# A change to a kernel

A Trainium2 kernel in raw Bass. Each change is traced through the code before it is run; then its result is given, and at the end why.

## The inputs

From the reference program:

~~~python
kernel_name = 'mk_gps_d2_gnn_r16_07cff4'
~~~

The reference program's inputs, by name, type and shape:

~~~text
x: float32 [3125, 256]
src: int32 [50000]
dst: int32 [50000]
L0_gnn_weight: float32 [256, 256]
L0_gnn_attn_l: float32 [4, 64]
L0_gnn_attn_r: float32 [4, 64]
L0_mix_w_qkv: float32 [768, 256, 5]
L0_mix_bn_gamma: float32 [768]
L0_mix_bn_beta: float32 [768]
L0_mix_w_dw: float32 [768, 1, 5]
L0_mix_w_pw: float32 [768, 32, 1]
L0_mix_w_res: float32 [256, 512, 1]
L0_mix_b_res: float32 [256]
L0_ffn_W_gat: float32 [256, 16]
L0_ffn_att_src: float32 [4, 4]
L0_ffn_att_dst: float32 [4, 4]
L0_ffn_b_gat: float32 [16]
L0_ffn_ln_gamma: float32 [16]
L0_ffn_ln_beta: float32 [16]
L0_ffn_W1: float32 [4, 256, 512]
L0_ffn_b1: float32 [4, 512]
L0_ffn_W2: float32 [4, 512, 256]
L0_ffn_b2: float32 [4, 256]
L0_ffn_edge_index: int32 [2, 65536]
L1_gnn_W_w: float32 [256, 256]
L1_gnn_W_b: float32 [256]
L1_gnn_a: float32 [256]
L1_mix_Wq: float32 [256, 256]
L1_mix_bq: float32 [256]
L1_mix_Wk: float32 [256, 256]
L1_mix_bk: float32 [256]
L1_mix_Wv: float32 [256, 256]
L1_mix_bv: float32 [256]
L1_mix_Wo: float32 [256, 256]
L1_mix_bo: float32 [256]
L1_mix_W1: float32 [256, 1024]
L1_mix_b1: float32 [1024]
L1_mix_W2: float32 [1024, 256]
L1_mix_b2: float32 [256]
L1_mix_ln1_g: float32 [256]
L1_mix_ln1_b: float32 [256]
L1_mix_ln2_g: float32 [256]
L1_mix_ln2_b: float32 [256]
L1_ffn_Wr: float32 [256, 8]
L1_ffn_W1s: float32 [256, 1024]
L1_ffn_b1s: float32 [1024]
L1_ffn_W2s: float32 [1024, 256]
L1_ffn_b2s: float32 [256]
L1_ffn_W1p: float32 [8, 256, 1024]
L1_ffn_b1p: float32 [8, 1024]
L1_ffn_W2p: float32 [8, 1024, 256]
L1_ffn_b2p: float32 [8, 256]
~~~

## The kernel

This version passes the check below. Parts that the changes do not touch are left out, as marked.

~~~python
import math
import numpy as np
import concourse.bass as bass
from concourse import mybir
from contextlib import ExitStack
FP32 = mybir.dt.float32
FP16 = mybir.dt.float16
BF16 = mybir.dt.bfloat16
I32 = mybir.dt.int32
ALU = mybir.AluOpType
ACT = mybir.ActivationFunctionType
AX = mybir.AxisListType
N = 3125
P = 125
NT = N // P
D = 256
K2 = D // 128
CH = 4 * P
NCH = N // CH
# ... lines 20 to 24 left out
KB = 32
COLS0 = 512
COLS1 = 400
BC = 16
class Net:
    def __init__(self, nc, io):
        self.nc, self.io = nc, io
        self.keep = ExitStack()
        self.scope = self.keep
        self.sems = []
    def sem(self, name):
        self.sems.append(self.nc.alloc_semaphore(name))
        return self.sems[-1]
    def sb(self, name, shape, dt=FP32):
        return self.scope.enter_context(self.nc.sbuf_tensor(name, shape, dt))
    def dram(self, name, shape, dt=FP32):
        return self.nc.dram_tensor(name, shape, dt).ap()
class Stage:
    def __init__(self, m):
        self.m = m
# ... lines 45 to 55 left out
    def __init__(self, m, name, size):
        self.all = m.sb(name, [128, size])
        self.used = 0
    def take(self, name, shape):
        lo, size = self.used, math.prod(shape[1:])
        self.used += size
        piece = self.all[:shape[0], lo:lo + size]
        return piece if len(shape) == 2 else piece.rearrange("p (a b) -> p a b", a=shape[1])
class Loads:
    def __init__(self, m, name):
        self.sem, self.all = m.sem(name), 0
# ... lines 67 to 76 left out
def chunks(eng, body):
    with eng.Fori(0, NCH) as c:
        body(c, 4)
    body(NCH, 1)
# ... lines 81 to 91 left out
    m.X = m.sb("X", [P, NT * D])
    m.ident = m.sb("ident", [128, 128])
    m.ps = [m.keep.enter_context(nc.psum_tensor(f"bank{i}", [128, 512], FP32)) for i in range(8)]
# ... lines 95 to 98 left out
        def _(sp):
            sp.dma_start(m.X[:, :].rearrange("p (t d) -> p t d", d=D),
                         m.io["x"].rearrange("(t p) d -> p t d", p=P)).then_inc(loaded, 16)
            sp.wait_ge(loaded, 16)
        @block.gpsimd
        def _(pool):
            pool.memset(m.ident[:, :], 0.0)
            pool.drain()
            pool.affine_select(out=m.ident[:, :], in_=m.ident[:, :], compare_op=ALU.not_equal, fill=1.0,
                               base=0, pattern=[[-1, 128]], channel_multiplier=1)
            pool.drain()
LAG = 3
def turn_tiles(m, block, tag, ready, first=None, product=None):
    turned, moved = m.sem(tag + "_turned"), m.sem(tag + "_moved")
# ... lines 113 to 136 left out
        def body(t, j):
            act.wait_ge(turned, t + 1)
            act.copy(xt[:, :, at(t, P)],
                     m.ps[j][:, 0:K2 * P].rearrange("p (k n) -> p k n", k=K2)).then_inc(moved, 1)
# ... lines 141 to 162 left out
    def __init__(self, m, tag, ROW):
        self.m, self.ROW = m, ROW
        self.w = m.sb(tag + "_w", [128, K2, ROW])
        self.loads, self.stored = Loads(m, tag + "_loaded"), Loads(m, tag + "_stored")
        self.w_ready, self.made, self.kept = m.sem(tag + "_w_ready"), m.sem(tag + "_made"), m.sem(tag + "_kept")
# ... lines 168 to 208 left out
                def _(sp):
                    product.load(sp)
                    product.store(sp)
# ... lines 212 to 215 left out
class Gnn0Nodes(NodeProduct):
    H, C = 4, 64
# ... lines 218 to 224 left out
    def load(self, sp):
        io = self.m.io
        self.loads(sp, self.w[:, :, 0:D], io["L0_gnn_weight"].rearrange("(k p) d -> p k d", p=128))
        for i, name in enumerate(("L0_gnn_attn_r", "L0_gnn_attn_l")):
            self.loads(sp, self.att[:, i, :], io[name].rearrange("h c -> (h c)").partition_broadcast(128))
    def store(self, sp):
        m, H = self.m, self.H
# ... lines 232 to 239 left out
        w, att, prod, H = self.w, self.att, self.prod, self.H
# ... lines 241 to 252 left out
class Gnn0Edges:
    H, C = 4, 64
    def __init__(self, m):
        H, C = self.H, self.C
        self.m = m
        self.idx = m.sb("g0_idx", [P, 2, NT], I32)
        self.near = m.sb("g0_near", [P, NT, D + H])
# ... lines 260 to 263 left out
        self.loads, self.rows = Loads(m, "g0_idx_loaded"), Loads(m, "g0_rows")
        self.e_ready, self.e_exp = m.sem("g0_e_ready"), m.sem("g0_e_exp")
    def load(self, sp):
        self.loads(sp, self.idx[:, 0, :], self.m.io["first_dst"])
        self.loads(sp, self.idx[:, 1, :], self.m.io["first_src"])
# ... lines 269 to 291 left out
        m, H, C, e, tot, near, mix = self.m, self.H, self.C, self.e, self.tot, self.near, self.mix
# ... lines 293 to 371 left out
    nc, io = m.nc, m.io
# ... lines 373 to 383 left out
        def _(sp):
            edges.load(sp)
            loads(sp, wq[:, :, :], io["w_qkv_t"].rearrange("(k p) o -> p k o", p=128))
            loads(sp, gb[:, 0, :], io["L0_mix_bn_gamma_cols"])
            loads(sp, gb[:, 1, :], io["L0_mix_bn_beta_cols"])
        @block.gpsimd
        def _(pool):
            edges.gather(pool)
# ... lines 392 to 404 left out
            def body(c, nt):
                for o in range(OC):
                    dve.wait_ge(copied, c * OC + o + 1 + OC)
                    dve.bn_stats(st[:, o, at(c, 6)], m.QT[:, bass.ds(c * CH + o * N, nt * P)])
# ... lines 409 to 428 left out
            def body(c, nt):
                for o in range(OC):
                    act.wait_ge(made, c * OC + o + 1)
                    act.copy(m.QT[:, bass.ds(c * CH + o * N, nt * P)], m.ps[o][:, 0:nt * P]).then_inc(copied, 1)
# ... lines 433 to 450 left out
    nc, io = m.nc, m.io
    G = 4
# ... lines 453 to 490 left out
        def _(pool):
            pool.memset(pw[:, :, :], 0.0).then_inc(zeroed, 1)
# ... lines 493 to 651 left out
class Edges:
    def __init__(self, m, tag, cols):
        self.tag, self.cols = tag, cols
        self.key = m.sb(tag + "_key", [128, cols])
        self.other = m.sb(tag + "_other", [128, cols], I32)
        self.start = m.dram(tag + "_start", [KEYS + 1], I32)
# ... lines 658 to 665 left out
    last = dve.scalar_tensor_tensor(r, q, -float(cols), pos, ALU.mult, ALU.add)
# ... lines 667 to 694 left out
            pool.affine_select(out=m.neg16[:, :], in_=m.neg16[:, :], compare_op=ALU.is_gt, fill=-1.0,
                               base=0, pattern=[[1, 128]], channel_multiplier=-1)
            pool.tensor_copy(m.ident16[:, :], m.ident[:, :])
            pool.drain()
# ... lines 699 to 705 stand in the diff
        self.ki = m.sb(tag + "_ki", [128, cols], I32)
# ... lines 707 to 713 stand in the diff
        self.tot = m.sb(tag + "_tot", [128, KB])
        self.start = m.sb(tag + "_start_sb", [128, KB])
        self.start_i = m.sb(tag + "_start_i", [128, KB], I32)
        self.rsum = m.sb(tag + "_rsum", [128, 1])
        self.pick = m.sb(tag + "_pick", [128, BC, KB])
        self.far = m.sb(tag + "_far", [128, 8, cols], FP16)
        self.sq, self.sr, self.nsr = (m.sb(tag + x, [128, KB]) for x in ("_sq", "_sr", "_nsr"))
# ... lines 721 to 731 left out
        self.hi = [halves[:, i * 1024:i * 1024 + 512].rearrange("p (t b) -> p t b", b=KB) for i in range(2)]
        self.lo = [halves[:, i * 1024 + 512:(i + 1) * 1024].rearrange("p (t b) -> p t b", b=KB) for i in range(2)]
# ... lines 734 to 777 left out
    def vector(self, dve):
        self.vector_setup(dve)
        tiles(dve, self.nb, 4, lambda t, j: self.vector_count(dve, t, j))
        dve.wait_ge(self.used1, self.nb + 2)
# ... lines 782 to 786 left out
        def body(t, j):
            self.vector_choose(dve, t, j)
            self.vector_split(dve, t + 2, j)
            self.vector_hots(dve, t + 3, (t - j % 4) * 8 + 16 * ((j % 4 + 3) // 2 + 1), j + 3)
# ... lines 791 to 800 left out
    def vector_setup(self, dve):
        ed, cols = self.ed, self.cols
        twice = lambda x: x.unsqueeze(2).broadcast_to((128, cols, 2))
        dve.sem_inc(self.used1, 2)
        dve.sem_inc(self.picked, 2)
        dve.sem_inc(self.used4, 4)
# ... lines 807 to 847 left out
        before = self.H3[:, at(t, BC), :]
# ... lines 849 to 859 left out
        cols = self.cols
# ... lines 861 to 889 left out
    def vector_finish(self, dve):
        m, ed, cols = self.m, self.ed, self.cols
        moved, marks = 2 * self.nb + 4, 2 * self.nb + 8
# ... lines 893 to 912 left out
    def tensor(self, pe):
        m, nb = self.m, self.nb
# ... lines 915 to 923 left out
        def body(t, j):
            for g in range(4):
                ahead = (g + 3) // 4
                self.tensor_same(pe, t + ahead, (g + 3) % 4, j + ahead)
                self.tensor_rank(pe, t, g, j)
# ... lines 929 to 932 left out
        for near, far, blocks, first in ((m.ps[6], m.ps[7], nb, 0), (m.ps[0], m.ps[1], 2, nb)):
            near, far = near[:, 0:self.cols], far[:, 0:self.cols]
# ... lines 935 to 989 left out
    def scalar(self, act):
        act.sem_inc(self.kept1, 2)
        act.sem_inc(self.masked, 4)
        act.sem_inc(self.ranked, 4)
        tiles(act, self.nb, 4, lambda t, j: self.scalar_count(act, t, j))
        act.wait_ge(self.totaled, 1)
        act.copy(self.tot[:, :], self.m.ps[7][:, 0:KB]).then_inc(self.tot_kept, 1)
# ... lines 997 to 1001 left out
    def scalar_count(self, act, t, j):
        act.wait_ge(self.used1, t + 3)
        act.copy(self.H[:, bass.ds(t * (BC * KB) + KB, BC * KB)], self.m.ps[j % 2][:, :]).then_inc(self.kept1, 1)
# ... lines 1005 to 1009 left out
    def scalar_move(self, act, t, u, bias):
        for h in range(2):
            act.wait_ge(self.used4, t * 2 + h + 3)
            for c in range(4):
# ... lines 1014 to 1024 stand in the diff
            @block.vector
            def _(dve):
                s.vector(dve)
            @block.tensor
            def _(pe):
                s.tensor(pe)
            @block.scalar
            def _(act):
                s.scalar(act)
def nodes_of(table, lo=0):
    return table[lo:lo + N].rearrange("(t p) -> p t", p=P)
class Spread:
    def __init__(self, m, tag, ed, H):
        self.H = H
# ... lines 1039 to 1041 left out
        self.lo = m.sb(tag + "_lo", [P, NT])
        self.hi = m.sb(tag + "_hi", [P, NT])
        self.has = m.sb(tag + "_has", [P, NT])
class SpreadLogits:
    def __init__(self, m, tag, ed, sp_, table, logits):
        H, cols = sp_.H, ed.cols
        self.m, self.ed, self.sp_, self.table, self.logits = m, ed, sp_, table, logits
# ... lines 1049 to 1054 left out
        self.first = m.sb(tag + "_first", [128, 1])
        self.own = m.sb(tag + "_own", [128, H])
        self.loads, self.rows, self.back = (Loads(m, tag + x) for x in ("_bounds_loaded", "_rows_placed", "_raw_loaded"))
        self.zeroed, self.cleared, self.idx_ready, self.own_sem = (
            m.sem(tag + x) for x in ("_zeroed", "_cleared", "_idx_ready", "_own"))
    def bounds(self, sp):
        with self.m.nc.allow_non_contiguous_dma(reason="one word per node"):
            self.loads(sp, self.lo_i[:, :], nodes_of(self.ed.start))
            self.loads(sp, self.hi_i[:, :], nodes_of(self.ed.start, 1))
    def sync(self, sp):
        sp.wait_ge(self.zeroed, 1)
        sp.dma_start(self.placed.rearrange("(p t) h -> p (t h)", p=128), self.zero[:, :]).then_inc(self.cleared, 16)
        sp.wait_ge(self.rows.sem, 16 * NT)
        self.back(sp, self.raw, self.placed.rearrange("(p t) h -> p t h", p=128))
    def gpsimd(self, pool):
        pool.memset(self.zero[:, :], 0.0).then_inc(self.zeroed, 1)
        pool.wait_ge(self.idx_ready, 1)
        pool.indirect_dma_start(out=self.own[:, :], out_offset=None, in_=self.table,
                                in_offset=bass.IndirectOffsetOnAxis(ap=self.first_i[:, :], axis=0)
                                ).then_inc(self.own_sem, 16)
        pool.wait_ge(self.cleared, 16)
        for t in range(NT):
            pool.indirect_dma_start(out=self.placed,
                                    out_offset=bass.IndirectOffsetOnAxis(ap=self.dst_i[:, t:t + 1], axis=0),
                                    in_=self.logits[:, t, :], in_offset=None,
                                    bounds_check=128 * self.ed.cols - 1, oob_is_err=False).then_inc(self.rows.sem, 16)
    def positions(self, dve):
        sp_, ed, cols, first, dst = self.sp_, self.ed, self.ed.cols, self.first, self.dst
        E = 128 * cols
# ... lines 1084 to 1101 left out
    def spread(self, dve):
        sp_ = self.sp_
        dve.wait_ge(self.back.sem, 16)
# ... lines 1105 to 1109 left out
def spread_logits(m, tag, ed, sp_, table, logits, beside=lambda block: None):
# ... lines 1111 to 1115 left out
            def _(sp):
                s.bounds(sp)
                s.sync(sp)
            @block.gpsimd
            def _(pool):
                s.gpsimd(pool)
            @block.vector
            def _(dve):
                s.positions(dve)
                s.spread(dve)
def carry_rows(m, tag, ed, H, F, last, table, beside=None):
    nc, cols = m.nc, ed.cols
    W = H * F + 2 * H
    with Stage(m):
# ... lines 1130 to 1138 left out
        dg_ready, wide, a_ready, expd, wt_ready, turned, back, summed, row_ready, stored = (
            m.sem(tag + x) for x in ("_dg_ready", "_wide", "_a_ready", "_expd", "_wt_ready", "_turned",
                                     "_back", "_summed", "_row_ready", "_stored"))
        with nc.Block() as block:
            @block.vector
            def _(dve):
# ... lines 1145 to 1170 left out
                dve.drain().then_inc(back, 1)
# ... lines 1172 to 1179 left out
            def _(act):
                act.wait_ge(a_ready, 1)
                act.activation(wt[:, :, :], a[:, :, :], ACT.Exp).then_inc(expd, 1)
            @block.tensor
            def _(pe):
# ... lines 1185 to 1192 left out
                pe.wait_ge(back, 1)
# ... lines 1194 to 1198 left out
            @block.sync
            def _(sp):
                if beside is not None:
                    beside(sp)
# ... lines 1203 to 1209 stand in the diff
    GT = 5
    with Stage(m):
        end = m.sb(tag + "_end", [P, NT])
        part = m.sb(tag + "_part", [P, NT])
# ... lines 1214 to 1222 left out
        rows = [m.sem(f"{tag}_rows{i}") for i in range(2)]
        node_sem = m.sem(tag + "_node_sem")
        with nc.Block() as block:
            @block.gpsimd
            def _(pool):
# ... lines 1228 to 1230 left out
                for t in range(NT):
# ... lines 1232 to 1234 left out
                    for dst, table, idx in ((ends[i], result, end_i), (carried[i], carry, part_i)):
                        pool.indirect_dma_start(out=dst[:, t % GT, :], out_offset=None, in_=table,
                                                in_offset=bass.IndirectOffsetOnAxis(ap=idx[:, t:t + 1], axis=0)
                                                ).then_inc(rows[i], 16)
            @block.vector
            def _(dve):
# ... lines 1241 to 1247 left out
                for g in range(NT // GT):
# ... lines 1249 to 1252 left out
                    dve.wait_ge(rows[g % 2], 32 * GT * (g // 2 + 1))
# ... lines 1254 to 1283 left out
                    for j in range(GT):
                        for h in range(H):
# ... lines 1286 to 1289 left out
                            dve.scalar_tensor_tensor(den[:, t, h:h + 1], rc[:, j, d], wc[:, j, h:h + 1],
                                                     den[:, t, h:h + 1], ALU.mult, ALU.add)
                    if own_e is not None:
                        dve.drain()
                        for j in range(GT):
                            for h in range(H):
                                f, t = slice(h * F, (h + 1) * F), g * GT + j
                                dve.scalar_tensor_tensor(agg[:, t, f], own_f[:, t, f], ws[:, j, h:h + 1], agg[:, t, f],
# ... lines 1298 to 1320 stand in the diff
        super().__init__(m, "gn", self.H * self.F + 2 * self.H)
        HF, H = self.H * self.F, self.H
        m.gat_src = m.dram("gat_src", [N, HF + H])
        m.gat_dst = m.dram("gat_dst", [N, H])
        self.hg = hg
        self.att = m.sb("gn_att", [128, 2, HF])
        self.prod = m.sb("gn_prod", [128, 2, K2, HF])
    def load(self, sp):
        io, HF = self.m.io, self.H * self.F
        self.loads(sp, self.w[:, :, 0:HF], io["L0_ffn_W_gat"].rearrange("(k p) d -> p k d", p=128))
        for i, name in enumerate(("L0_ffn_att_src", "L0_ffn_att_dst")):
            self.loads(sp, self.att[:, i, :], io[name].rearrange("h c -> (h c)").partition_broadcast(128))
    def store(self, sp):
        m = self.m
        for t in range(0, NT, 5):
            ts = slice(t, t + 5)
            sp.wait_ge(self.kept, t + 5 + 4)
            self.stored(sp, m.gat_src.rearrange("(t p) c -> p t c", p=P)[:, ts, :], self.hg[:, ts, 0:20])
            self.stored(sp, m.gat_dst.rearrange("(t p) c -> p t c", p=P)[:, ts, :], self.hg[:, ts, 20:24])
        sp.wait_ge(self.stored.sem, self.stored.all)
    def prepare(self, dve):
        w, H, HF = self.w, self.H, self.H * self.F
# ... lines 1343 to 1347 left out
        for i in range(2):
            for k in range(K2):
                dve.tensor_reduce(w[:, k, HF + H * i:HF + H * (i + 1)],
                                  self.prod[:, i, k, :].rearrange("p (h c) -> p h c", h=H), AX.X, ALU.add)
# ... lines 1352 to 1358 stand in the diff
    nb = cols // BC
    m.agg0 = m.sb("agg0", [P, NT, HF])
# ... lines 1361 to 1408 stand in the diff
            e_ready, e_exp = m.sem("ge_e_ready"), m.sem("ge_e_exp")
            with nc.Block() as block:
                @block.vector
                def _(dve):
                    e = spread.ke
# ... lines 1414 to 1440 left out
                    dve.sem_inc(e_ready, 1)
                @block.scalar
                def _(act):
                    act.wait_ge(e_ready, 1)
                    act.activation(spread.ke[:, :, :], spread.ke[:, :, :], ACT.Exp)
                    act.activation(dec[:, :, :], dec[:, :, :], ACT.Exp)
                    act.drain().then_inc(e_exp, 1)
                @block.sync
                def _(sp):
                    sp.wait_ge(e_ready, 2)
# ... lines 1451 to 1459 stand in the diff
                dve.tensor_scalar(den[:, :, :], den[:, :, :], 1e-16, None, ALU.add)
                dve.drain()
                dve.reciprocal(den[:, :, :], den[:, :, :])
                dve.drain()
                for h in range(H):
                    f = m.agg0[:, :, h * F:(h + 1) * F]
                    dve.tensor_tensor(f, f, den[:, :, h].unsqueeze(2).broadcast_to((P, NT, F)), ALU.mult)
# ... lines 1467 to 1483 left out
def gates0(m):
    nc, io = m.nc, m.io
    H, E, C = 4, 4, 16
    m.gate0 = m.sb("gate0", [P, NT, E])
# ... lines 1488 to 1500 left out
            def _(sp):
                for i, name in enumerate(("L0_ffn_b_gat", "L0_ffn_ln_gamma", "L0_ffn_ln_beta")):
                    loads(sp, par[:, i, :], io[name].partition_broadcast(P))
            @block.gpsimd
            def _(pool):
                pool.memset(low[:, :, :], 1.0)
                pool.drain()
                pool.affine_select(out=low[:, :, :], in_=low[:, :, :], compare_op=ALU.is_gt, fill=0.0,
                                   base=0, pattern=[[1, E], [-1, E]], channel_multiplier=0)
                pool.drain().then_inc(low_ready, 1)
# ... lines 1511 to 1551 left out
            def _(act):
                act.wait_ge(var_ready, 1)
                act.sqrt(var[:, :], var[:, :]).then_inc(std_ready, 1)
                act.wait_ge(s_ready, 1)
                act.activation(s[:, :, :], s[:, :, :], ACT.Exp).then_inc(s_exp, 1)
class ExpertWeights:
    def __init__(self, m, tag, F, ring, place=None):
        FC, self.ring = F // 128, ring
        place = place or m.sb
        self.w1 = [place(f"{tag}_w1_{i}", [128, K2, F]) for i in range(ring)]
        self.w2 = [place(f"{tag}_w2_{i}", [128, FC, D]) for i in range(ring)]
        self.b1 = [place(f"{tag}_b1_{i}", [128, FC]) for i in range(ring)]
        self.b2 = [place(f"{tag}_b2_{i}", [P, D]) for i in range(ring)]
        self.arrived = [m.sem(f"{tag}_arrived{i}") for i in range(ring)]
        self.landed = [0] * ring
    def load(self, sp, e, w1, b1, w2, b2):
        i = e % self.ring
        self.landed[i] += 64
        sp.dma_start(self.w1[i][:, :, :], w1.rearrange("(k p) f -> p k f", p=128)).then_inc(self.arrived[i], 16)
# ... lines 1571 to 1618 stand in the diff
    full = min(hi, NCH)
    per_expert = 4 * (full - lo) + (hi - full)
    with Stage(m):
        hT = m.sb(tag + "_hT", [128, FC, CH])
        y = [m.sb(f"{tag}_y{i}", [P, D]) for i in range(2)]
        landed = {}
        up, acted, down, added, read = (m.sem(f"{tag}_{x}") for x in ("up", "acted", "down", "added", "read"))
        def some_chunks(eng, body):
            with eng.Fori(0, full - lo) as c:
                body(c, 4)
            if hi > NCH:
                body(NCH - lo, 1)
        with nc.Block() as block:
            if beside is not None:
                @block.gpsimd
                def _(pool):
                    beside(pool)
            if load is not None:
                @block.sync
                def _(sp):
                    for e in range(len(gates)):
                        if e >= w.ring:
                            sp.wait_ge(added, (e - w.ring + 1) * per_expert + 2)
# ... lines 1642 to 1644 left out
            def _(pe):
                for e in range(len(gates)):
                    i = (first + e) % w.ring
                    pe.wait_ge(w.arrived[i], landed.get(e, w.landed[i]))
                    def body(c, nt):
                        for f in range(FC):
                            pe.wait_ge(acted, (e * (hi - lo) + c) * FC + f + 1)
# ... lines 1652 to 1655 left out
                            last.then_inc(up, 1)
                        pe.wait_ge(acted, (e * (hi - lo) + c) * FC + FC + 4)
                        for j in range(nt):
# ... lines 1659 to 1663 left out
                            last.then_inc(down, 1)
                    some_chunks(pe, body)
            @block.scalar
            def _(act):
                act.sem_inc(acted, 4)
                for e in range(len(gates)):
                    i = (first + e) % w.ring
                    def body(c, nt):
                        act.wait_ge(read, e * per_expert + c * 4 + 1)
                        for f in range(FC):
                            act.wait_ge(up, (e * (hi - lo) + c) * FC + f + 1)
                            act.activation(hT[:, f, 0:nt * P], m.ps[f % 4][:, 0:nt * P], ACT.Gelu,
                                           bias=w.b1[i][:, f:f + 1]).then_inc(acted, 1)
                    some_chunks(act, body)
            @block.vector
            def _(dve):
                dve.sem_inc(added, 2)
                dve.sem_inc(read, 1)
                for e, gate in enumerate(gates):
                    i = (first + e) % w.ring
                    def body(c, nt):
                        dve.drain()
                        for j in range(nt):
                            x = m.X[:, bass.ds(c * (4 * D) + (lo * 4 + j) * D, D)]
                            dve.wait_ge(down, e * per_expert + c * 4 + j + 1)
# ... lines 1689 to 1701 left out
TS = 256
class Routes:
    def __init__(self, m, tag, E):
        self.tag, self.E = tag, E
# ... lines 1706 to 1713 left out
        self.rows = m.sb(self.tag + "_rows", [128, self.tiles], I32)
# ... lines 1715 to 1717 left out
def find_routes(m, r, sel, gate):
    nc, E, tag, TL = m.nc, r.E, r.tag, r.tiles
    TOP = float(1 << 15)
    with Stage(m):
        count, before, pos, pick = (m.sb(tag + x, [128, NT, E]) for x in ("_count", "_before", "_pos", "_pick"))
# ... lines 1723 to 1729 left out
            def _(pool):
                pool.iota(line[:, :], [[1, 1]], base=0, channel_multiplier=1,
                          allow_small_or_imprecise_dtypes=True).then_inc(lined, 1)
            @block.tensor
            def _(pe):
                s = sel.rearrange("p t e -> p (t e)")
                pe.matmul(m.ps[0][:, 0:NT * E], m.low[:P, :], s, start=True, stop=True)
                pe.matmul(m.ps[1][:, 0:NT * E], m.ones[:P, 0:128], s, start=True, stop=True).then_inc(counted, 1)
# ... lines 1738 to 1795 left out
def routed_experts(m, r, packed, F):
    nc, tag, TL = m.nc, r.tag, r.tiles
    FC, S = F // 128, TS // 128
    O2, OB1, OB2 = K2 * F, K2 * F + FC * D, K2 * F + FC * D + FC
    assert TL % 2 == 0
    with Stage(m):
        w = [m.sb(f"{tag}_w{i}", [128, OB2 + D]) for i in range(2)]
        w1 = [x[:, 0:O2].rearrange("p (k f) -> p k f", k=K2) for x in w]
        w2 = [x[:, O2:OB1].rearrange("p (f d) -> p f d", d=D) for x in w]
        xs = [m.sb(f"{tag}_xs{i}", [128, S, D]) for i in range(2)]
        xT = [m.sb(f"{tag}_xT{i}", [128, K2, TS]) for i in range(2)]
        hT = [m.sb(f"{tag}_hT{i}", [128, FC, TS]) for i in range(2)]
# ... lines 1808 to 1810 left out
        turned, x_ready, up, acted, down, y_read, y_made = (
            m.sem(f"{tag}_{x}") for x in ("turned", "x_ready", "up", "acted", "down", "y_read", "y_made"))
# ... lines 1813 to 1886 left out
                def take(i, j):
                    dve.wait_ge(turned, i + 1)
                    dve.tensor_copy(xT[j][:, :, :], m.ps[6][:, :].rearrange("p (k c) -> p k c", k=K2)).then_inc(x_ready, 1)
# ... lines 1890 to 1900 left out
class Combine:
    R = 8
    def __init__(self, m, r):
        self.m, self.r = m, r
        self.near = [m.sb(f"{r.tag}_near{j}", [P, 2, D]) for j in range(self.R)]
        self.rows = [m.sem(f"{r.tag}_rows{j}") for j in range(self.R)]
        self.free = m.sem(r.tag + "_free")
# ... lines 1908 to 1929 left out
class Gnn1Nodes(NodeProduct):
    H, F = 2, 128
# ... lines 1932 to 1936 left out
        self.bias = m.sb("h1_bias", [128, self.ROW])
# ... lines 1938 to 1942 left out
        io, F = self.m.io, self.F
# ... lines 1944 to 1951 left out
        def body(t, j):
            sp.wait_ge(self.kept, t + 5)
            sp.dma_start(m.wh_dram[t * P:(t + 1) * P, :], self.row[j][:, 0:D + self.H]).then_inc(self.row_stored[j], 16)
# ... lines 1955 to 1960 left out
        w, bias, att, prod, H = self.w, self.bias, self.att, self.prod, self.H
# ... lines 1962 to 1990 left out
def gnn1_edges_mix1(m, ed):
    nc, io = m.nc, m.io
    H, F, cols = 2, 128, ed.cols
    HF, W = D, D + 2 * H
    with Stage(m):
        spread = Spread(m, "he", ed, H)
        result = m.dram("he_result", [128 * cols, W])
        carry = m.dram("he_carry", [128, W + 1])
        last = m.sb("he_last", [128, W])
# ... lines 2000 to 2005 left out
        agg = m.sb("he_agg", [P, NT, HF])
        den = m.sb("he_den", [P, NT, H])
# ... lines 2008 to 2013 left out
            def _(sp):
                sp.dma_start(own[:, :, :], m.wh_dram.rearrange("(t p) c -> p t c", p=P)[:, :, 0:HF]).then_inc(own_loaded, 16)
# ... lines 2016 to 2037 left out
        self.w1 = m.sb("m1_w1", [128, K2, FF])
        self.w2 = m.sb("m1_w2", [128, FF // 128, D])
        self.bq = m.sb("m1_bq", [128, K2])
        self.b1 = m.sb("m1_b1", [128, FF // 128])
# ... lines 2042 to 2045 left out
    nc, io = m.nc, m.io
# ... lines 2047 to 2144 left out
            def _(act):
                def body(t, j):
                    act.wait_ge(kexp, 2 * t + 1)
                    act.activation(k_low[j][:, :], k_low[j][:, :], ACT.Exp).then_inc(kexp, 1)
                tiles(act, NT, 2, body)
def sums_and_mix1(m, x, ed, spread, result, last):
    nc = m.nc
    H, F, cols = 2, 128, ed.cols
    HF, W = D, D + 2 * H
    FC = FF // 128
    nb = cols // BC
    R = 4
# ... lines 2157 to 2165 left out
        hT = m.sb("m1_hT", [128, FC, CH])
# ... lines 2167 to 2174 left out
        rows, stored = ([m.sem(f"he_{k}{i}") for i in range(R)] for k in ("rows", "stored"))
# ... lines 2176 to 2195 left out
                def body(t, j):
                    sp.wait_ge(summed, t + 1)
                    sp.sem_inc(m.spare, 1)
                    sp.dma_start(result.rearrange("(p t) w -> p t w", p=128)[:, at(t, BC), :], buf[j][:, :, :]
                                 ).then_inc(stored[j], 16)
# ... lines 2201 to 2244 left out
                act.sem_inc(S["acted"], 4)
# ... lines 2246 to 2433 left out
def gates1(m, load_next):
    nc, io = m.nc, m.io
    E = 8
# ... lines 2437 to 2448 left out
            def _(sp):
                loads(sp, wr[:, :, :], io["L1_ffn_Wr"].rearrange("(k p) e -> p k e", p=128))
                load_next(sp)
            @block.gpsimd
            def _(pool):
                pool.memset(low[:, :, :], 1.0)
                pool.drain()
                pool.affine_select(out=low[:, :, :], in_=low[:, :, :], compare_op=ALU.is_gt, fill=0.0,
                                   base=0, pattern=[[1, E], [-1, E]], channel_multiplier=0)
                pool.drain().then_inc(low_ready, 1)
# ... lines 2459 to 2461 left out
                def body(t, j):
                    for k in range(K2):
                        x = pe.matmul(m.ps[0][:P, t * E:(t + 1) * E], m.XT[:, bass.ds(t * P + k * N, P)], wr[:, k, :],
                                      start=k == 0, stop=k == K2 - 1)
                    x.then_inc(made, 1)
# ... lines 2467 to 2494 left out
            def _(act):
                act.wait_ge(s_ready, 1)
                act.activation(s[:, :, :], s[:, :, :], ACT.Exp).then_inc(s_exp, 1)
def store(m):
    out_stored = m.sem("out_stored")
    with m.nc.Block() as block:
        @block.sync
        def _(sp):
            sp.dma_start(m.io["out"].rearrange("(t p) d -> p t d", p=P),
                         m.X[:, :].rearrange("p (t d) -> p t d", d=D)).then_inc(out_stored, 16)
            sp.wait_ge(out_stored, 16)
def program(nc, io, stop=99):
    m = Net(nc, io)
    with m.keep:
        constants(m)
        sort_constants(m)
        m.scratch = m.sb("XN", [128, NT * D])
        m.XN = m.scratch[:P, :]
        ed1 = Edges(m, "s1", COLS1)
        m.XT = m.sb("XT", [128, K2 * N])
        routes = Routes(m, "x1", 8)
        with Stage(m):
# ... lines 2517 to 2522 stand in the diff
                mix0_log(m)
                with Stage(m):
                    m.QT = m.sb("QT", [128, OC * N])
                    with Stage(m):
                        mix0_qkv(m, Gnn0Edges(m))
                    mix0_attention(m, routes)
            if stop >= 3:
                m.hg = m.sb("hg", [P, NT, 24])
# ... lines 2531 to 2564 stand in the diff
                with Stage(m):
                    layer_norm(m, "ln2", Gnn1Nodes(m, m.s_logits))
                gnn1_edges_mix1(m, ed1)
        if stop >= 5:
            layer_norm(m, "ln3")
            with Stage(m):
# ... lines 2571 to 2579 left out
                def beside(pool):
                    scatter_nodes(m, routes, pool, placed.sem)
                    pool.wait_ge(placed.sem, placed.all)
# ... lines 2583 to 2596 left out
def pack_experts(W1, b1, W2, b2):
    E, _, F = W1.shape
    by_line = lambda w: w.reshape(E, -1, 128, w.shape[-1]).transpose(0, 2, 1, 3).reshape(E, 128, -1)
    parts = [by_line(W1), by_line(W2), by_line(b1[:, :, None]), np.repeat(b2[:, None, :], 128, axis=1)]
    return np.ascontiguousarray(np.concatenate(parts, axis=2).reshape(E * 128, -1))
# ... lines 2602 to 2613 left out
    cols = lambda v: np.ascontiguousarray(v.reshape(-1, 128).T)
# ... lines 2615 to 2622 left out
def kernel(**inputs):
# ... lines 2624 to 2627 left out
    io = {k: nc.dram_tensor("in_" + k, a.shape, mybir.dt.from_np(a.dtype), kind="ExternalInput").ap()
          for k, a in arrays.items()}
    io["out"] = nc.dram_tensor("out", (N, D), FP32, kind="ExternalOutput").ap()
# ... lines 2631 to 2633 left out
~~~

## The check

Each version is built for the chip and then run in the instruction-level simulator with its race detector on. The run must end, and the outputs must be finite and agree with the reference within bounds. A version can fail by a data race, a semaphore race, a deadlock, NaN or inf, wrong values, a read of memory that it has not written, or a refusal by the build. The simulator fills memory that was never written with NaN and refuses most reads of bytes that still belong to an earlier tile. The race detector takes semaphore waits and drains, with what follows from them, as order. Queue order serves between TensorE's matmuls and transposes, except in the row-tile case below; on another engine it does not order a compute instruction's write after an earlier compute instruction's read, whatever the distance. It also counts as data races, when nothing orders them, two engines on one PSUM bank and 32-partition quadrant, reads included; two matmuls from different row tiles of one tiling mode into one bank and quadrant; and two Pool instructions in which different Q7 cores both read or both write the same 16 partitions, the cores being counted from each operand's start partition. A wait on an engine's compute instruction covers its earlier compute instructions. Most reads of SBUF or PSUM bytes last written under another tensor's name are refused, padding included.

## Change 1, to the kernel above

~~~diff
--- before.py
+++ after.py
@@ -699,7 +699,7 @@
 class Sort:
     MID = 1562.0
     SPLIT = 3221225472.0
-    def __init__(self, m, ed, key_in, other_in, line_in, arena=None):
+    def __init__(self, m, ed, key_in, other_in, line_in):
         self.m, self.ed, self.key_in, self.other_in, self.line_in = m, ed, key_in, other_in, line_in
         cols, tag = ed.cols, ed.tag
         self.cols, self.nb = cols, cols // BC
@@ -707,7 +707,7 @@
         self.a2 = m.sb(tag + "_a2", [128, cols, 2], FP16)
         self.b2 = m.sb(tag + "_b2", [128, cols, 2], FP16)
         self.val2 = m.sb(tag + "_val2", [128, cols, 2], FP16)
-        self.H = arena.all if arena is not None else m.sb(tag + "_H", [128, (cols + 1) * KB])
+        self.H = m.sb(tag + "_H", [128, (cols + 1) * KB])
         self.H3 = self.H[:, 0:(cols + 1) * KB].rearrange("p (t b) -> p t b", b=KB)
         self.ob = [m.sb(f"{tag}_ob{i}", [128, BC, KB], BF16) for i in range(4)]
         self.tmp = m.sb(tag + "_tmp", [128, 1024])
@@ -1014,11 +1014,10 @@
                 last = act.activation(self.far[:, 4 * h + c, :], self.m.row16[:, 0:self.cols], ACT.Sign,
                                       bias=bias[:, bass.ds(u * BC + 8 * h + 4 + c, 1)])
             last.then_inc(self.far4, 1)
-def sort_edges(m, ed, key_in, other_in, line_in, beside=lambda block: None, arena=None):
+def sort_edges(m, ed, key_in, other_in, line_in):
     with Stage(m):
-        s = Sort(m, ed, key_in, other_in, line_in, arena)
+        s = Sort(m, ed, key_in, other_in, line_in)
         with m.nc.Block() as block:
-            beside(block)
             @block.sync
             def _(sp):
                 s.sync(sp)
@@ -1203,7 +1202,7 @@
                 sp.wait_ge(row_ready, 1)
                 sp.dma_start(table, row[:, :]).then_inc(stored, 16)
                 sp.wait_ge(stored, 16)
-def merge_nodes(m, tag, ed, sp_, H, F, result, carry, agg, den, own_e=None, own_f=None, early=None, first=0):
+def merge_nodes(m, tag, ed, sp_, H, F, result, carry, agg, den, own_e=None, own_f=None):
     nc, cols = m.nc, ed.cols
     HF = H * F
     W = HF + 2 * H
@@ -1298,23 +1297,13 @@
                                                          ALU.mult, ALU.add)
                         dve.tensor_tensor(den[:, ts, :], den[:, ts, :], ws[:, :, :], ALU.add)
                     dve.drain().then_inc(free, 1)
-            if early is not None:
-                @block.tensor
-                def _(pe):
-                    early.tensor(pe, 0, first, NCH + 1)
-                    early.tensor(pe, 1, 0, NCH + 1)
             @block.scalar
             def _(act):
-                parts = [(0, first, first + 1), (0, first + 1, first + 2), (0, first + 2, NCH + 1), (1, 0, 1), (1, 1, 2)]
                 for g in range(NT // GT):
-                    if early is not None:
-                        early.scalar(act, *parts[g])
                     act.wait_ge(exps, g + 1)
                     for x in (we, wc) + ((ws,) if own_e is not None else ()):
                         last = act.activation(x[:, :, :], x[:, :, :], ACT.Exp)
                     act.drain().then_inc(expd, 1)
-                if early is not None:
-                    early.scalar(act, 1, 2, NCH + 1)
 class GatNodes(NodeProduct):
     H, F = 4, 4
     def __init__(self, m, hg):
@@ -1352,7 +1341,7 @@
         dve.drain().then_inc(self.w_ready, 1)
     def rows(self, t):
         return self.hg[:, t, :]
-def gat_edges(m, ed, next_edges, next_lists, w, near, early, load_early, arena):
+def gat_edges(m, ed, ex, near, arena):
     nc, io = m.nc, m.io
     H, F, cols = 4, 4, ed.cols
     HF, W = H * F, H * F + 2 * H
@@ -1361,48 +1350,53 @@
     with Stage(m):
         last = m.sb("ge_last", [128, W])
         G = near[:, :].rearrange("p (t f) -> p t f", f=HF + H)
-        AHEAD = 4
-        rows = [m.sem(f"ge_rows{i}") for i in range(AHEAD)]
-        def beside(block):
-            @block.gpsimd
-            def _(pool):
-                for c in range(cols):
-                    if c >= AHEAD:
-                        pool.wait_ge(rows[c % AHEAD], 16 * (c // AHEAD))
-                    pool.indirect_dma_start(out=G[:, c, :], out_offset=None, in_=m.gat_src,
-                                            in_offset=bass.IndirectOffsetOnAxis(ap=ed.other[:, c:c + 1], axis=0)
-                                            ).then_inc(rows[c % AHEAD], 16)
-                for i in range(AHEAD):
-                    pool.wait_ge(rows[i], 16 * (cols // AHEAD))
-        sort_edges(m, next_edges, *next_lists, beside, arena)
-        with nc.Block() as block:
-            @block.sync
-            def _(sp):
-                load_early(sp, 1)
         spread = Spread(m, "ge", ed, H)
         own_e = m.sb("ge_own_e", [P, NT, H])
         den = m.sb("ge_den", [P, NT, H])
         dst_logits = m.sb("ge_dst_logits", [P, NT, H])
         result = m.dram("ge_result", [128 * cols, W])
         carry = m.dram("ge_carry", [128, W + 1])
-        with nc.Block() as block:
-            @block.vector
-            def _(dve):
-                dve.tensor_copy(dst_logits[:, :, :], m.hg[:, :, 20:24])
-                dve.tensor_tensor(own_e[:, :, :], m.hg[:, :, 16:20], m.hg[:, :, 20:24], ALU.add)
-                dve.drain()
-                dve.scalar_tensor_tensor(own_e[:, :, :], own_e[:, :, :], 0.2, own_e[:, :, :], ALU.mult, ALU.max)
-        early = early()
         r_stored = m.sem("ge_r_stored")
-        FIRST = 3
-        def beside_spread(block):
-            @block.tensor
-            def _(pe):
-                early.tensor(pe, 0, 0, FIRST)
-            @block.scalar
-            def _(act):
-                early.scalar(act, 0, 0, FIRST)
-        spread_logits(m, "gs", ed, spread, m.gat_dst, dst_logits, beside_spread)
+        with Stage(m):
+            s = SpreadLogits(m, "gs", ed, spread, m.gat_dst, dst_logits)
+            rows = [m.sem(f"ge_rows{i}") for i in range(2)]
+            logits_ready = m.sem("ge_logits_ready")
+            with nc.Block() as block:
+                @block.sync
+                def _(sp):
+                    s.bounds(sp)
+                    ex.load(sp)
+                    s.sync(sp)
+                    ex.store(sp)
+                @block.gpsimd
+                def _(pool):
+                    pool.wait_ge(logits_ready, 1)
+                    s.gpsimd(pool)
+                    for t in range(nb):
+                        for c in range(t * BC, (t + 1) * BC):
+                            pool.indirect_dma_start(out=G[:, c, :], out_offset=None, in_=m.gat_src,
+                                                    in_offset=bass.IndirectOffsetOnAxis(ap=ed.other[:, c:c + 1], axis=0)
+                                                    ).then_inc(rows[t % 2], 16)
+                        pool.wait_ge(rows[t % 2], 16 * BC * (t // 2 + 1))
+                @block.vector
+                def _(dve):
+                    dve.tensor_copy(dst_logits[:, :, :], m.hg[:, :, 20:24])
+                    dve.tensor_tensor(own_e[:, :, :], m.hg[:, :, 16:20], m.hg[:, :, 20:24], ALU.add)
+                    dve.drain().then_inc(logits_ready, 1)
+                    dve.scalar_tensor_tensor(own_e[:, :, :], own_e[:, :, :], 0.2, own_e[:, :, :], ALU.mult, ALU.max)
+                    s.positions(dve)
+                    ex.vector(dve, 0)
+                    s.spread(dve)
+                    for e in range(1, 4):
+                        ex.vector(dve, e)
+                @block.tensor
+                def _(pe):
+                    for e in range(4):
+                        ex.tensor(pe, e)
+                @block.scalar
+                def _(act):
+                    for e in range(4):
+                        ex.scalar(act, e)
         with Stage(m):
             R = arena.all[:, 0:cols * W].rearrange("p (t w) -> p t w", w=W)
             dec = m.sb("ge_dec", [128, cols, H])
@@ -1451,9 +1445,9 @@
                     sp.dma_start(result.rearrange("(p t) w -> p t w", p=128), R[:, :, :]).then_inc(r_stored, 16)
         def reload(sp):
             sp.wait_ge(r_stored, 16)
-            load_early(sp, 2)
+            ex.reload(sp)
         carry_rows(m, "gc", ed, H, F, last, carry, reload)
-        merge_nodes(m, "gm", ed, spread, H, F, result, carry, m.agg0, den, own_e, m.hg, early, FIRST)
+        merge_nodes(m, "gm", ed, spread, H, F, result, carry, m.agg0, den, own_e, m.hg)
         with nc.Block() as block:
             @block.vector
             def _(dve):
@@ -1571,48 +1565,82 @@
         sp.dma_start(self.b1[i][:, :], b1).then_inc(self.arrived[i], 16)
         sp.dma_start(self.w2[i][:, :, :], w2.rearrange("(k p) d -> p k d", p=128)).then_inc(self.arrived[i], 16)
         sp.dma_start(self.b2[i][:, :], b2.partition_broadcast(P)).then_inc(self.arrived[i], 16)
-class EarlyExperts:
-    def __init__(self, m, tag, w, F, hT, out):
-        self.m, self.w, self.FC, self.hT, self.out = m, w, F // 128, hT, out
-        self.up, self.acted, self.down, self.moved = (m.sem(f"{tag}_{x}") for x in ("up", "acted", "down", "moved"))
-    def some_chunks(self, eng, lo, hi, body):
-        with eng.Fori(0, min(hi, NCH) - lo) as c:
-            body(c + lo if lo else c, 4)
-        if hi > NCH:
-            body(NCH, 1)
-    def tensor(self, pe, e, lo, hi):
-        m, w, FC, i = self.m, self.w, self.FC, e % self.w.ring
-        pe.wait_ge(w.arrived[i], w.landed[i])
+class Experts0:
+    E, FC = 4, 4
+    def __init__(self, m, near, arena):
+        self.m = m
+        self.w = ExpertWeights(m, "x0", 512, self.E, arena.take)
+        self.hT = arena.take("x0_hT", [128, self.FC, CH])
+        self.place = [near[:P, 0:NT * D], arena.all[:P, 0:NT * D], arena.all[:P, NT * D:2 * NT * D], m.XN]
+        self.y_dram = [m.dram(f"x0_y{e}", [P, NT * D]) for e in range(self.E - 1)]
+        self.up, self.acted, self.down, self.kept, self.stored = (
+            m.sem("x0_" + x) for x in ("up", "acted", "down", "kept", "stored"))
+        self.back = m.sem("x0_back")
+    def load(self, sp):
+        io = self.m.io
+        for e in range(self.E):
+            self.w.load(sp, e, io["L0_ffn_W1"][e], io["L0_ffn_b1_cols"][e], io["L0_ffn_W2"][e], io["L0_ffn_b2"][e])
+    def store(self, sp):
+        for e in range(self.E - 1):
+            for c in range(NCH + 1):
+                lo, hi = c * 4 * D, min((c + 1) * 4, NT) * D
+                sp.wait_ge(self.kept, e * NT + min(4 * c + 4, NT) + 2)
+                sp.dma_start(self.y_dram[e][:, lo:hi], self.m.XN[:, lo:hi]).then_inc(self.stored, 16)
+        sp.wait_ge(self.stored, 16 * (self.E - 1) * (NCH + 1))
+    def reload(self, sp):
+        for e in range(self.E - 1):
+            sp.dma_start(self.place[e], self.y_dram[e]).then_inc(self.back, 16)
+    def tensor(self, pe, e):
+        m, w, FC = self.m, self.w, self.FC
+        pe.wait_ge(w.arrived[e], w.landed[e])
         def body(c, nt):
             for f in range(FC):
                 pe.wait_ge(self.acted, c * FC + (e * (NCH + 1) * FC + f + 1))
                 for k in range(K2):
-                    last = pe.matmul(m.ps[f % 4][:, 0:nt * P], w.w1[i][:, k, f * 128:(f + 1) * 128],
+                    last = pe.matmul(m.ps[f % 4][:, 0:nt * P], w.w1[e][:, k, f * 128:(f + 1) * 128],
                                      m.XT[:, bass.ds(c * CH + k * N, nt * P)], start=k == 0, stop=k == K2 - 1)
                 last.then_inc(self.up, 1)
             pe.wait_ge(self.acted, c * FC + (e * (NCH + 1) * FC + FC + 4))
             for j in range(nt):
-                pe.wait_ge(self.moved, c * 4 + (e * NT + j + (2 if j == 0 else 1)))
+                pe.wait_ge(self.kept, c * 4 + (e * NT + j + (2 if j == 0 else 1)))
                 for f in range(FC):
-                    last = pe.matmul(m.ps[4 + j % 2][:P, 0:D], self.hT[:, f, j * P:(j + 1) * P], w.w2[i][:, f, :],
+                    last = pe.matmul(m.ps[4 + j % 2][:P, 0:D], self.hT[:, f, j * P:(j + 1) * P], w.w2[e][:, f, :],
                                      start=f == 0, stop=f == FC - 1)
                 last.then_inc(self.down, 1)
-        self.some_chunks(pe, lo, hi, body)
-    def scalar(self, act, e, lo, hi):
-        m, w, FC, i = self.m, self.w, self.FC, e % self.w.ring
-        if e == 0 and lo == 0:
+        chunks(pe, body)
+    def scalar(self, act, e):
+        m, w, FC = self.m, self.w, self.FC
+        if e == 0:
             act.sem_inc(self.acted, 4)
-            act.sem_inc(self.moved, 2)
         def body(c, nt):
             for f in range(FC):
                 act.wait_ge(self.up, c * FC + (e * (NCH + 1) * FC + f + 1))
                 act.activation(self.hT[:, f, 0:nt * P], m.ps[f % 4][:, 0:nt * P], ACT.Gelu,
-                               bias=w.b1[i][:, f:f + 1]).then_inc(self.acted, 1)
+                               bias=w.b1[e][:, f:f + 1]).then_inc(self.acted, 1)
+        chunks(act, body)
+    def vector(self, dve, e):
+        m, w = self.m, self.w
+        if e == 0:
+            dve.sem_inc(self.kept, 2)
+        def body(c, nt):
+            if e:
+                dve.wait_ge(self.stored, c * 16 + 16 * ((e - 1) * (NCH + 1) + 1))
             for j in range(nt):
-                act.wait_ge(self.down, c * 4 + (e * NT + j + 1))
-                act.copy(self.out[e][:, bass.ds(c * (4 * D) + j * D, D)], m.ps[4 + j % 2][:P, 0:D]
-                         ).then_inc(self.moved, 1)
-        self.some_chunks(act, lo, hi, body)
+                dve.wait_ge(self.down, c * 4 + (e * NT + j + 1))
+                dve.tensor_tensor(m.XN[:, bass.ds(c * (4 * D) + j * D, D)], m.ps[4 + j % 2][:P, 0:D], w.b2[e][:, :],
+                                  ALU.add).then_inc(self.kept, 1)
+        chunks(dve, body)
+def combine0(m, ex):
+    with m.nc.Block() as block:
+        @block.vector
+        def _(dve):
+            dve.wait_ge(ex.back, 16 * (ex.E - 1))
+            for e in (3, 0, 1, 2):
+                for t in range(NT):
+                    x = m.X[:, t * D:(t + 1) * D]
+                    dve.scalar_tensor_tensor(x, ex.place[e][:, t * D:(t + 1) * D], m.gate0[:, t, e:e + 1], x,
+                                             ALU.mult, ALU.add)
+                dve.drain()
 def experts(m, tag, w, gates, F, load=None, first=0, lo=0, hi=NCH + 1, beside=None, after_tile=None):
     nc = m.nc
     FC = F // 128
@@ -2517,6 +2545,7 @@
             if stop >= 3:
                 ed0 = Edges(m, "s0", COLS0)
                 sort_edges(m, ed0, io["key0"], io["other0"], io["line0"])
+                sort_edges(m, ed1, io["key1"], io["other1"], io["line1"])
             with Stage(m):
                 layer_norm(m, "ln0", Gnn0Nodes(m))
             if stop >= 2:
@@ -2531,34 +2560,11 @@
                 with Stage(m):
                     layer_norm(m, "ln1", GatNodes(m, m.hg))
                 arena = Arena(m, "arena", (COLS1 + 1) * KB)
-                w = ExpertWeights(m, "x0", 512, 2, arena.take)
-                load0 = lambda sp, e: w.load(sp, e, io["L0_ffn_W1"][e], io["L0_ffn_b1_cols"][e], io["L0_ffn_W2"][e],
-                                             io["L0_ffn_b2"][e])
-                b2 = arena.take("x0_b2_early", [P, 2, D])
-                b2_loaded = m.sem("x0_b2_early_loaded")
-                def load_early(sp, count):
-                    for e in range(count):
-                        load0(sp, e)
-                        sp.dma_start(b2[:, e, :], io["L0_ffn_b2"][e].partition_broadcast(P)).then_inc(b2_loaded, 16)
                 near = m.sb("ge_near", [128, COLS0 * 20])
-                y_early = [m.XN, near[:P, 0:NT * D]]
-                hT = arena.take("x0_hT_early", [128, 4, CH])
-                early = lambda: EarlyExperts(m, "xe", w, 512, hT, y_early)
-                gat_edges(m, ed0, ed1, (io["key1"], io["other1"], io["line1"]), w, near, early, load_early, arena)
+                ex = Experts0(m, near, arena)
+                gat_edges(m, ed0, ex, near, arena)
                 gates0(m)
-                gates = [lambda t, e=e: m.gate0[:, :, e][:, bass.ds(t, 1)] for e in range(4)]
-                def add_early(dve, c, j):
-                    dve.drain()
-                    dve.wait_ge(b2_loaded, 48)
-                    y = [y_early[e][:, bass.ds(c * (4 * D) + j * D, D)] for e in range(2)]
-                    for e in range(2):
-                        dve.tensor_tensor(y[e], y[e], b2[:, e, :], ALU.add)
-                    for e in range(2):
-                        dve.drain()
-                        x = m.X[:, bass.ds(c * (4 * D) + j * D, D)]
-                        dve.scalar_tensor_tensor(x, y[e], gates[e](c * 4 + j), x, ALU.mult, ALU.add)
-                    dve.drain()
-                experts(m, "x0", w, gates[2:], 512, load0, first=2, after_tile=add_early)
+                combine0(m, ex)
         if stop >= 4:
             with Stage(m):
                 m.s_logits = m.sb("s_logits", [P, NT, 2])
~~~

### Trace

1. The diff, hunk by hunk.
 - `Sort`/`sort_edges`: the arena and `beside` arguments go, and H is its own tensor again.
 - `merge_nodes`: the early PE and ACT expert work goes.
 - `gat_edges`: the ed1 sort goes. One block now holds bounds, expert loads, spread, row gathers (`ge_rows0/1`, `ge_logits_ready`) and four experts. `reload` calls `ex.reload`.
 - `Experts0` replaces `EarlyExperts`: ring 4, hT in the arena, banks 0-3 up and 4-5 down. Its semaphores are up, acted, down, kept, stored, back. XN is spilled to `y_dram[0..2]`.
 - `combine0` is new and replaces `experts(...)` for layer 0.
 - `program`: the ed1 sort follows the ed0 sort, and the arena takes change.

2. Does the arena hold its pieces? It has 401*32 = 12832 words. One expert takes 1024 + 1024 + 4 + 256 = 2308, four take 9232, and hT adds 2000, giving 11232. R needs 512*24 = 12288. The two arena places end at 12800. All fit. `near` has 10240 words against 6400. Every view keeps the name `arena`, `ge_near` or `XN`.

3. Sort move. The ed0 sort already allocates H with 513*32 words at this point, and ed1 needs 401*32. ed1's key and other tensors were allocated before in both versions. `scratch` is free, since ln0 comes later. Semaphores: new are 6 + 4 arrived + 2 rows + 1 = 13, while the removed ones are 4 + 2 + 4 + 5 + 1 = 16.

4. PE and ACT on the up side. PE waits `acted >= c*4 + e*28 + f + 1`, and ACT seeds 4. For global group i the wait is i+1, so group i-4 has left the same bank. Checks: e=0, c=0, f=0 waits 1 with seed 4; e=1, c=0, f=0 waits 29, meaning 25 activations, and group 24 was the last user of bank 0. The wait before the down matmuls is `+ FC + 4`: 8 at the first chunk, so all four hT slices are there. ACT rewrites hT only after `up` of the next chunk, which follows this chunk's down matmuls in PE order; MATMULs complete in program order. Closed.

5. Down side. DVE seeds `kept` with 2. For tile n = 25e + 4c + j, PE waits n+2 at j=0 and n+1 otherwise. At e=1, n=25 waits 27, so tile 24 (c=6, bank 4) has been read; bank 4 is reused at once, and j=0 covers it. At n=26 the wait is 27, and bank 5's last user was tile 23. Middle: n=5 (c=1, j=1) waits 6, so tile 3 has left bank 5. DVE waits `down >= n+1`. The weights, b2 included, are covered through PE's `arrived[e] >= 64`, a full total with one load per slot.

6. Deadlock? SP issues bounds and loads, then `s.sync` waits on `zeroed` from Pool, which first waits `logits_ready` from DVE's opening instructions. The rows placed need `idx_ready` from `s.positions`, which needs the bounds. DVE then runs expert 0, which waits on no `stored`, and `s.spread` waits for `back`, which SP issues before `ex.store`. Expert 1 needs stores that SP has by then reached. There is no cycle on the printed lines.

7. Gathers. The 16 DMAs of a batch share `rows[t % 2]`, and the wait is 256*(t//2 + 1): 256 at t=0 and t=1, 4096 at t=31. Each wait follows immediately and equals everything issued on that semaphore, so no other increment can stand in. Sound.

8. The spill. SP runs `wait_ge(self.kept, e*NT + min(4*c+4, NT) + 2)`, then a DMA from `XN[:, lo:hi]` with `.then_inc(self.stored, 16)`. At e=0 the waits are 6, 10, 14, 18, 22, 26, 27. Between two stores SP does not wait on `stored`; its only such wait is after all 21. DVE at e=0 skips the wait, so all seven stores of expert 0 can be in flight together on one semaphore.

9. What does DVE's wait establish? At e=1, c=0 it is `stored >= 16`, at c=1 32, at c=6 112; at e=2, c=0 it is 16*8 = 128. The wait for 16 is meant for store 0. Can another store's increments meet it? Stores 1 to 6 are issued once `kept` reaches 10 to 27, all possibly before store 0 lands. The Trainium skill's DMA page says completion is not FIFO per issuing engine, and that with two DMAs in flight on one semaphore the wait for an earlier one can pass on the later one's increments, so it asks for one semaphore per in-flight slot. Question: does another edge order store 0 before expert 1? `s.spread` between them waits `back.sem`, whose DMA SP issued before the stores. `down` and `kept` come from compute only. Nothing closes it.

10. Consequence. After `stored >= 16`, DVE writes `m.XN[:, 0:256]`, which store 0 may still be reading. At c=1 the wait for 32 can likewise be met by stores 0 and 2. The wait for 112 at c=6 equals all seven stores of expert 0, but store (1,0) may already be issued by then and can fill it too. The ambiguity is in the wait itself.

11. Remaining places. `reload` writes `near` and the arena after `r_stored >= 16`, in a later block than the gathers into G. The y_dram reads follow SP's full wait of 16*21. `combine0` waits 48, all three reloads. XN keeps expert 3, which is never spilled. Each X tile is written by one `scalar_tensor_tensor` per expert, with a `dve.drain()` between experts. These hold.

12. Weighing. Addresses, banks and PE/ACT/DVE counts hold. The standing fault is the `stored` semaphore: intermediate thresholds with unordered DMAs behind them. It should be reported as a wait that different increments can meet, with the XN overwrite as its data-race consequence. The remaining doubt is whether the detector treats same-queue store completions as ordered. The forecast is a semaphore race at expert 1's first `stored` wait.

Verdict before the run: it fails with a semaphore race (chance of passing: 27 in 100).

### Result

The version failed with a semaphore race.

~~~text
SemaphoreRace: DVE (I-18147) waits for semaphore $111 x0_stored >= 16, which can be met by SP (I-7788) (incremented it to 16) and also by SP (I-7800) (incremented it to 112): on hardware the wait may pass after either.
~~~

## Trying a fix

Step 9 found this: DVE's first `x0_stored >= 16` is meant for SP I-7788, the first spill of expert 0, while SP I-7800, reaching 112, is its seventh. Each spill must land before SP issues the next; DVE's runtime `c` cannot index a Python list of semaphores.

~~~diff
--- before.py
+++ after.py
@@ -1587,5 +1587,5 @@
                 sp.wait_ge(self.kept, e * NT + min(4 * c + 4, NT) + 2)
                 sp.dma_start(self.y_dram[e][:, lo:hi], self.m.XN[:, lo:hi]).then_inc(self.stored, 16)
-        sp.wait_ge(self.stored, 16 * (self.E - 1) * (NCH + 1))
+                sp.wait_ge(self.stored, 16 * (e * (NCH + 1) + c + 1))
     def reload(self, sp):
         for e in range(self.E - 1):
~~~

Every later increment of `x0_stored` now follows the ones a DVE wait counts, so thresholds 16 to 112 and those of later experts name one store each. The last wait is 16 * 21, as before. SP waits only for a store already issued, so no cycle arises: DVE needs just the matching chunk of the previous expert. No space is added. The remaining risk is a second fault in left-out lines or in the reload, hidden until now. Chance of passing: 86 in 100.

The patched version passed the check.

The pass confirms that a wait on `x0_stored` after each spill removes the race; the patched version was not run on a chip. The patch cures the fault and gives up the overlap between spills. "Each spill must land before SP issues the next" is too strong: DVE's seven chunks could be unrolled in Python, with one semaphore for each. No other printed place needs mending.

## Why change 1 failed

The deciding rule comes from the Trainium skill's DMA page: completion is not FIFO per issuing engine, and two DMAs in flight on one semaphore can fill each other's count. Among DMAs in flight on one semaphore, an increment that a wait did not count is safe only when it is ordered after the wait or after the increments that the wait counted. Before the change the experts of layer 0 did not spill XN and had no `x0_stored` semaphore, so the wait that failed did not exist.

A chip could be harmed. By the page's rule, 125 partitions likely give k = 5, so each store adds 11 at once and two reach 22, past 16, before data lands. DVE could then overwrite XN while store 0 reads it, mixing expert 1 into `y_dram[0]` (not run).

The trace in hindsight. The forecast was right. Steps 8 and 9 decided it, and both hold. The result settles the doubt in step 12: in judging a wait on their shared semaphore, the detector does not take the increments of these same-queue stores as ordered. Step 3's claim that `scratch` is free and step 6's order through `s.positions` rest partly on left-out lines; the patched version's pass agrees with both. The XN overwrite named in step 10 has the same cause, and the patched version removes it with the same wait, since a DVE threshold is now reached only once the store it is meant for has landed.

To carry over. When several DMAs increment one semaphore and an engine waits for an intermediate count, look at each wait for the DMAs that it does not count: each of their increments must be ordered after the wait, or after the increments that it counts. Issue order on one queue does not fix which DMA completed.
